# A change to a kernel

A Trainium2 kernel in raw Bass. Each change is traced through the code before it is run; then its result is given, and at the end why.

## The inputs

From the reference program:

~~~python
kernel_name = 'mk_perceiver_d2_seqx_r8_c82c2b'
~~~

The reference program's inputs, by name, type and shape:

~~~text
x: float32 [128, 32, 128]
ctx_768: float32 [128, 257, 96]
L0_xattn_Wq: float32 [128, 1024]
L0_xattn_Wk: float32 [96, 1024]
L0_xattn_Wv: float32 [96, 1024]
L0_xattn_Wo: float32 [1024, 128]
L0_xattn_bo: float32 [128]
L0_attn_Wq: float32 [128, 16, 64]
L0_attn_Wk: float32 [128, 16, 64]
L0_attn_Wv: float32 [128, 16, 64]
L0_attn_Wo: float32 [16, 64, 128]
L0_attn_proj: float32 [64, 64]
L0_attn_W1: float32 [128, 512]
L0_attn_b1: float32 [512]
L0_attn_W2: float32 [512, 128]
L0_attn_b2: float32 [128]
L0_attn_ln1_g: float32 [128]
L0_attn_ln1_b: float32 [128]
L0_attn_ln2_g: float32 [128]
L0_attn_ln2_b: float32 [128]
L0_ffn_gate_w: float32 [8, 128]
L0_ffn_w1: float32 [8, 128, 128]
L0_ffn_b1: float32 [8, 128]
L0_ffn_w2: float32 [8, 128, 128]
L0_ffn_b2: float32 [8, 128]
L0_ffn_w3: float32 [8, 128, 128]
L0_ffn_b3: float32 [8, 128]
L0_ffn_sw1: float32 [256, 128]
L0_ffn_sw2: float32 [256, 128]
L0_ffn_sw3: float32 [128, 256]
L1_xattn_q_w: float32 [128, 128]
L1_xattn_q_b: float32 [128]
L1_xattn_kv_w: float32 [96, 256]
L1_xattn_kv_b: float32 [256]
L1_xattn_proj_w: float32 [128, 128]
L1_xattn_proj_b: float32 [128]
L1_attn_Wq: float32 [128, 128]
L1_attn_Wk: float32 [128, 128]
L1_attn_Wv: float32 [128, 128]
L1_attn_Wo: float32 [128, 128]
L1_attn_bo: float32 [128]
L1_ffn_gate_w: float32 [32, 128]
L1_ffn_expert_gate: float32 [32, 64, 128]
L1_ffn_expert_up: float32 [32, 64, 128]
L1_ffn_expert_down: float32 [32, 128, 64]
L1_ffn_shared_gate_w: float32 [64, 128]
L1_ffn_shared_up_w: float32 [64, 128]
L1_ffn_shared_down_w: float32 [128, 64]
~~~

## The kernel

This version passes the check below. Parts that the changes do not touch are left out, as marked.

~~~python
from contextlib import ExitStack
import numpy as np
import concourse.bass as bass
from concourse import mybir
F32 = mybir.dt.float32
F32R = mybir.dt.float32r
ACT = mybir.ActivationFunctionType
ALU = mybir.AluOpType
AX = mybir.AxisListType
B, N, D = 128, 32, 128
P = 128
T = B * N // P
# ... lines 13 to 15 left out
H = 16
# ... lines 17 to 24 left out
E0, E1 = 8, 32
# ... lines 26 to 31 left out
        sb = lambda n, s: ctx.enter_context(nc.sbuf_tensor(n, s, F32))
# ... lines 33 to 35 left out
        self.half = sb("half", [P, 5, T])
# ... lines 37 to 41 left out
        self.ps = ctx.enter_context(nc.psum_tensor("ps", [P, 8, 512], F32))
    def sem(self, name):
        self.sems.append(self.nc.alloc_semaphore(name))
        return self.sems[-1]
# ... lines 46 to 70 left out
def split(nc, dve, hi, lo, src, count, n):
    nc.vector.tensor_copy(hi, src).then_inc(count, 1)
    dve.wait_ge(count, n + 1)
    return nc.vector.tensor_tensor(lo, src, hi.bitcast(F32), ALU.subtract)
def product(nc, out, left, right):
    nc.tensor.matmul(out, left[0], right[0], start=True, stop=False)
    nc.tensor.matmul(out, left[0], right[1], start=False, stop=False)
    return nc.tensor.matmul(out, left[1], right[0], start=False, stop=True)
# ... lines 79 to 81 left out
        sb = lambda n, s: ctx.enter_context(nc.sbuf_tensor(f"{name}_{n}", s, F32))
        sem = lambda n: k.sem(f"{name}_{n}")
        ps = k.ps
        scale = DH0 ** -0.5
# ... lines 86 to 124 left out
        out_mm, x_ok, last_ok = sem("out_mm"), sem("x_ok"), sem("last_ok")
# ... lines 126 to 517 left out
    sb = lambda n, size: ctx.enter_context(nc.sbuf_tensor(f"l1_{n}", size, F32))
# ... lines 519 to 527 left out
        sb = lambda n, s: ctx.enter_context(nc.sbuf_tensor(f"{name}_{n}", s, F32))
        sem = lambda n: k.sem(f"{name}_{n}")
        ps = k.ps
        scale = DH1 ** -0.5
# ... lines 532 to 553 left out
        ln, sh_ok, xn_ok, xt_mm, xt_sb = sem("ln"), sem("sh_ok"), sem("xn_ok"), sem("xt_mm"), sem("xt_sb")
# ... lines 555 to 558 left out
        lt_ok, last_ok, out_mm, x_ok = sem("lt_ok"), sem("last_ok"), sem("out_mm"), sem("x_ok")
# ... lines 560 to 875 left out
def performer_weights(nc, ctx, w):
# ... lines 877 to 880 left out
    bufs = {n: ctx.enter_context(nc.sbuf_tensor(f"enc_{n}", size, F32)) for n, size in sizes.items()}
    return bufs, [(bufs[n], w[n]) for n in sizes]
def stage_performer(nc, k, bufs, kept):
    dn = float(DH0) ** -0.25
    with ExitStack() as ctx:
        sb = lambda n, s: ctx.enter_context(nc.sbuf_tensor(f"enc_{n}", s, F32))
        ps = k.ps
# ... lines 888 to 891 left out
        with ExitStack() as att:
# ... lines 893 to 896 left out
            wide = sbr("wide", [P, 10, H * DH0])
            xs = sbr("xs", [P, T, 2, P])
            shift = sb("shift", [P, T])
            W_Q, W_DQ, W_K, W_DK, W_V = range(5)
            NG = T // 4
# ... lines 902 to 904 left out
            eq, ek = sb("eq", [P, 2, 1024]), sb("ek", [P, 1024])
# ... lines 906 to 922 left out
            NH = len(held)
            stored, back = [sem(f"stored{n}") for n in range(NH)], [sem(f"back{n}") for n in range(2)]
# ... lines 925 to 968 left out
            def _(pe):
# ... lines 970 to 1010 left out
                def scores():
# ... lines 1012 to 1089 left out
            def _(act):
                half = dn * 0.5 ** 0.5
                def step(t, j, has, turns):
# ... lines 1093 to 1102 left out
                    if has(0):
                        nc.scalar.activation(xr[:, j, :], at(k.x, t), ACT.Identity, bias=shift[:, bass.ds(t, 1)],
                                             scale=k.rstd[:, bass.ds(t, 1)]).then_inc(xr_ok, 1)
# ... lines 1106 to 1126 left out
                def normal(g):
                    if g > 1:
                        act.wait_ge(xt_mm, g - 1)
                    for n in (2, 3):
                        t = 4 * g + n
                        last = nc.scalar.activation(xn4[:, g % 2, n, :], k.x[:, t, :], ACT.Identity,
                                                    bias=shift[:, t:t + 1], scale=k.rstd[:, t:t + 1])
# ... lines 1134 to 1279 left out
        with ExitStack() as net:
            sb = lambda n, s: net.enter_context(nc.sbuf_tensor(f"net_{n}", s, F32))
            sem = lambda n: k.sem(f"net_{n}")
            PART = 4
            NG = T // PART
# ... lines 1285 to 1289 left out
            low, m = sb("low", [P, 2, 512]), sb("m", [P, 2, 512])
            hT = sb("hT", [P, 2, NF, 512])
            f4, neg_half, part = sb("f4", [P, 2, PART, D]), sb("neg_half", [P, PART]), sb("part", [P, 5, PART])
            f_mean, f_var, f_rstd, f_shift = [sb(n, [P, T]) for n in ("f_mean", "f_var", "f_rstd", "f_shift")]
            c_ok, xb_ok, half_set, p_ok, var_ok, root_ok, f_ok, fa_ok, g_ok, x_ok = [sem(n) for n in (
# ... lines 1295 to 1355 left out
            def _(dve):
# ... lines 1357 to 1398 left out
                def count_x(g):
                    dve.wait_ge(x_ok, g + 1)
                    nc.vector.nop(nofuse=True)
# ... lines 1402 to 1423 left out
                nc.vector.tensor_tensor(b1p[:, :], ps[:, Y_B, 0:NF], b1[:, :], ALU.add).then_inc(sum_ok, 1)
                dve.wait_ge(sum_ok, 1)
                nc.vector.tensor_scalar(up_bias[:, :], b1p[:, :], 1.0, None, ALU.add).then_inc(sum_ok, 1)
                nc.vector.tensor_scalar(down_bias[:, :], b1p[:, :], -1.0, None, ALU.mult).then_inc(sum_ok, 1)
                dve.wait_ge(w_mm, 2)
                nc.vector.tensor_tensor(row[:, :], rows[:, 1, :], ps[:, Y_B + 1, 0:D], ALU.subtract).then_inc(sum_ok, 1)
                dve.wait_ge(sum_ok, 4)
                nc.vector.tensor_tensor(row[:, :], row[:, :], rows[:, 2, :], ALU.add).then_inc(sum_ok, 1)
# ... lines 1432 to 1434 left out
            def _(act):
                rstd_act(nc, k, act, ln)
                def final(g, j):
                    act.wait_ge(f_ok, g + 1)
                    if g > 1:
                        act.wait_ge(x_ok, g - 1)
                    for n in range(PART):
                        t = PART * g + n
                        last = nc.scalar.activation(f4[:, j, n, :], res[:, t, :], ACT.Identity, bias=f_shift[:, t:t + 1],
                                                    scale=f_rstd[:, t:t + 1])
                    last.then_inc(fa_ok, 1)
                def turned(g, j):
                    act.wait_ge(tr_mm, g + 1)
                    nc.scalar.copy(nT[:, j, :], ps[:, T_B + j, :]).then_inc(tr_ok, 1)
                def below(g, c):
# ... lines 1450 to 1452 left out
                    nc.scalar.activation(low[:, c % 2, :], ps[:, U_B + c, :], ACT.Relu, bias=down_bias[:, c:c + 1],
                                         scale=-1.0).then_inc(low_ok, 1)
                def expo(g, c, reused):
# ... lines 1456 to 1458 left out
                    nc.scalar.activation(m[:, c % 2, :], low[:, c % 2, :], ACT.Exp, scale=-1.0).then_inc(m_ok, 1)
# ... lines 1460 to 1478 left out
            def _(pool):
                wide = [P, PART, D]
                def base(g, j):
                    pool.wait_ge(n_ok, PART * g + PART)
                    r, xs = part_of(res, g), part_of(k.x, g)
                    nc.gpsimd.tensor_tensor(r, n4[:, j, :, :], rows[:, 0:1, :].to_broadcast(wide),
# ... lines 1485 to 1487 left out
                    nc.gpsimd.tensor_tensor(r, r, row[:, None, :].to_broadcast(wide), ALU.add).then_inc(base_ok, 1)
                    nc.gpsimd.tensor_tensor(xs, xs, rows[:, 4:5, :].to_broadcast(wide), ALU.add).then_inc(xb_ok, 1)
                def step(g, j, has):
                    if has(1):
                        base(g + 1, 1 - j)
# ... lines 1493 to 1502 left out
                def added(g, j):
                    pool.wait_ge(fa_ok, g + 1)
                    n, xs = f4[:, j, :, :], part_of(k.x, g)
                    nc.gpsimd.tensor_tensor(n, n, rows[:, 3:4, :].to_broadcast(wide), ALU.mult).then_inc(g_ok, 1)
                    pool.wait_ge(g_ok, g + 1)
                    pool.wait_ge(xb_ok, g + 1)
                    nc.gpsimd.tensor_tensor(xs, n, xs, ALU.add).then_inc(x_ok, 1)
                nc.gpsimd.memset(neg_half[:, :], -0.5).then_inc(half_set, 1)
                pool.wait_ge(half_set, 1)
                base(0, 0)
# ... lines 1513 to 1516 left out
def ranked_mask(nc, dve, count, s, gt, eq, lower, mask, n, keep, base):
    shape = [P, T, n, n]
    mine, other = s[:, :, :, None].to_broadcast(shape), s[:, :, None, :].to_broadcast(shape)
    nc.vector.tensor_tensor(gt, other, mine, ALU.is_gt)
    nc.vector.tensor_tensor(eq, other, mine, ALU.is_equal).then_inc(count, 1)
    dve.wait_ge(count, base + 1)
    nc.vector.tensor_tensor(eq, eq, lower[:, None, :, :].to_broadcast(shape), ALU.mult).then_inc(count, 1)
    dve.wait_ge(count, base + 2)
    nc.vector.tensor_tensor(gt, gt, eq, ALU.add).then_inc(count, 1)
    dve.wait_ge(count, base + 3)
    nc.vector.tensor_reduce(mask, gt, AX.X, ALU.add).then_inc(count, 1)
    dve.wait_ge(count, base + 4)
    nc.vector.tensor_scalar(mask, mask, float(keep), None, ALU.is_lt).then_inc(count, 1)
    dve.wait_ge(count, base + 5)
def router_logits(nc, k, ctx, name, gate, gate_in, n_experts, logits, sb, sem):
    xn, xnT = sb("xn_r", [P, 2, D]), sb("xnT_r", [P, 2, P])
    xn_ok, xt_mm, xt_sb, lg_mm = sem("xn_ok_r"), sem("xt_mm_r"), sem("xt_sb_r"), sem("lg_mm")
    ps = k.ps
# ... lines 1535 to 1550 left out
    def scalar(act):
        with act.Fori(0, T // 2) as i:
            for j in range(2):
                act.wait_ge(xt_mm, 2 * i + j + 3)
                act.wait_ge(lg_mm, 2 * i + j + 1)
                nc.scalar.copy(xnT[:, j, :], ps[:, j, 0:P]).then_inc(xt_sb, 1)
# ... lines 1557 to 1563 stand in the diff
        sbr = lambda n, s: ctx.enter_context(nc.sbuf_tensor(f"m0_{n}", s, F32R))
        sem = lambda n: k.sem(f"m0_{n}")
        ps = k.ps
        gate, lower = sb("gate", [P, E0]), sb("lower", [P, E0, E0])
        w1, w2, w3 = sb("w1", [P, ED]), sb("w2", [P, ED]), sb("w3", [P, ED])
        bcols = sb("bcols", [P, 3, E0])
        sw12, sw3 = sb("sw12", [P, 4 * P]), sb("sw3", [P, 2, D])
        wide = sbr("wide", [P, 4, ED])
        xn4, xf = sb("xn4", [P, 2, 4, D]), sb("xf", [P, T, P])
        shift, mx = sb("shift", [P, T]), sb("mx", [P, T])
        lg = sb("lg", [P, T, E0])
        gt, eq, mask = sb("gt", [P, 4, E0, E0]), sb("eq", [P, 4, E0, E0]), sb("mask", [P, 4, E0])
        comb, ct, cb = sb("comb", [P, 2, 4, 2 * E0]), sb("ct", [2 * E0, 3, 512]), sb("cb", [P, 2, E0, 512])
# ... lines 1577 to 1583 stand in the diff
            sem(n) for n in "g_in w_in ln sh_set xv_ok xa_ok xt_mm xf_ok lg_mm st0 ex0_ok st ex_ok rk".split()]
        wh_ok, wl_ok, ba_ok, c_mm, c_ok, ct_ready = [sem(n) for n in "wh_ok wl_ok ba_ok c_mm c_ok ct_ready".split()]
# ... lines 1586 to 1594 stand in the diff
        turned_in = lambda g: xf[:, 4 * g:4 * g + 4, :].rearrange("p t q -> p (t q)")
        four = lambda b: ps[:, b, :].rearrange("p (t q) -> p t q", t=4)
        shared_no = lambda v: 2 * (v // UNITS) + SHARED.index(v % UNITS)
        is_shared = lambda v: v % UNITS in SHARED
        expert_no = lambda v: E0 * (v // UNITS) + v % UNITS - sum(s < v % UNITS for s in SHARED)
        unit_of = lambda n: [v for v in range(UNITS) if not is_shared(v)][n % E0] + UNITS * (n // E0)
        block = ctx.enter_context(nc.Block())
        @block.sync
        def _(sp):
            sp.dma_start(gate[:, :], w["gate"]).then_inc(g_in, 16)
            sp.dma_start(lower[:, :, :], w["lower"]).then_inc(g_in, 16)
            for dst, src in loads:
                sp.dma_start(dst[:], src).then_inc(w_in, 16)
            def spread(g):
                sp.wait_ge(ct_ok, g + 1)
# ... lines 1610 to 1616 stand in the diff
                                 src[None, :, :].to_broadcast([P, 2, 512])).then_inc(back[g % 2][n], 16)
            for g in range(NG):
                spread(g)
                if g == 1:
                    for dst, src in next_loads:
# ... lines 1622 to 1624 left out
        def _(pe):
            def route(g):
                pe.wait_ge(xf_ok, g + 1)
                for n in range(4):
                    t = 4 * g + n
                    last = nc.tensor.matmul(ps[:, L_B if g else FIRST_B, t * E0:t * E0 + E0], xf[:, t, :], gate[:, :],
                                            start=True, stop=True)
                last.then_inc(lg_mm, 1)
            def turn_gains(g, bank):
                pe.wait_ge(cb_ok, 2 * g + 2)
# ... lines 1635 to 1637 left out
                    pe.wait_ge(ct_ready, 1)
                if g > 2:
                    pe.wait_ge(x_ok, g - 2)
                pe.nop(nofuse=True)
                for n in range(4):
# ... lines 1643 to 1671 stand in the diff
                    c = SHARED.index(v % UNITS)
                    pe.wait_ge(sh_ok, shared_no(v) + 1)
                    if c == 0:
                        pe.wait_ge(ct_ok, min(g + 2, NG))
                        if g > 1:
                            pe.wait_ge(x_ok, g - 1)
                        pe.nop(nofuse=True)
                    for n in range(4):
                        last = nc.tensor.matmul(ps[:, ACC + g % 2, n * P:n * P + D], hh[:, v % 4, n * P:n * P + P],
                                                sw3[:, c, :], start=c + n == 0, stop=False)
                    last.then_inc(dn_mm, 1)
                else:
                    n = expert_no(v)
                    e = n % E0
                    pe.wait_ge(act_ok, v + 1)
                    if n > 1:
                        pe.wait_ge(y_ok, n - 1)
                    nc.tensor.matmul(ps[:, X2 + n % 2, :], w2[:, e * D:e * D + D], hh[:, v % 4, :],
                                     start=True, stop=True).then_inc(dn_mm, 1)
            def subtract_consts(g):
                if g == 0:
                    pe.wait_ge(ct_ready, 1)
                for n in range(4):
                    nc.tensor.matmul(ps[:, ACC + g % 2, n * P:n * P + D], ct[0:E0, g % 3, n * P:n * P + P], const_T[:, :],
                                     start=False, stop=False)
            def turn_back(g):
                pe.wait_ge(acc_ok, (E0 - 1) * (g + 1))
                for n in range(4):
                    last = nc.tensor.matmul(ps[:, ACC + g % 2, n * P:n * P + D], acc[:, g % 2, n * P:n * P + P], k.ident[:, :],
                                            start=False, stop=n == 3)
                last.then_inc(at_mm, 1)
            def consts():
                pe.wait_ge(ba_ok, 1)
                for e in range(E0):
                    last = nc.tensor.matmul(ps[:, ACC + 1, e * E0:e * E0 + E0], w2[:, e * D:e * D + D], b1_act[:, :],
                                            start=True, stop=True)
                last.then_inc(c_mm, 1)
            def turn_consts():
                pe.wait_ge(c_ok, 2)
                nc.tensor.transpose(ps[0:E0, ACC + 1, 0:P], const[:, :], k.ident[:, :]).then_inc(constT_mm, 1)
            pe.wait_ge(g_in, 32)
            for g in range(NG):
                if g > 1:
                    pe.wait_ge(xf_ok, g - 1)
                pe.wait_ge(xv_ok, g + 1)
                pe.wait_ge(xa_ok, g + 1)
                for n in range(4):
                    last = nc.tensor.transpose(ps[:, X_B + g % 2, n * P:n * P + P], xn4[:, g % 2, n, :], k.ident[:, :])
# ... lines 1720 to 1726 stand in the diff
            pe.wait_ge(w_in, LOADED)
            pe.wait_ge(wl_ok, 3)
            for v in range(0, NV, 2):
                g, i = v // UNITS, v % UNITS
                up(v)
                up(v + 1)
                if v == 2:
                    pe.wait_ge(st0, 2)
                    pe.wait_ge(st, 2)
# ... lines 1736 to 1742 left out
                if g == 0:
                    if i == 2:
                        turn_gains(1, ACC)
                        consts()
                    if i == 4:
                        turn_consts()
                if i == 8 and g < NG - 2:
                    turn_gains(g + 2, ACC + (g + 1) % 2)
            down(NV - 2)
            down(NV - 1)
# ... lines 1753 to 1755 left out
        def _(act):
            def normal(g):
                if g > 1:
                    act.wait_ge(xt_mm, g - 1)
                for n in (2, 3):
                    t = 4 * g + n
                    last = nc.scalar.activation(xn4[:, g % 2, n, :], k.x[:, t, :], ACT.Identity, bias=shift[:, t:t + 1],
                                                scale=k.rstd[:, t:t + 1])
                last.then_inc(xa_ok, 1)
            def turned(g):
                act.wait_ge(xt_mm, g + 1)
                nc.scalar.copy(xf[:, 4 * g:4 * g + 4, :], four(X_B + g % 2)).then_inc(xf_ok, 1)
            def weights_high():
                act.wait_ge(w_in, LOADED)
                for n, src in enumerate((w1, w3)):
# ... lines 1771 to 1776 stand in the diff
            def gains_out(g):
                act.wait_ge(ct_mm, g + 1)
                if g > 2:
# ... lines 1780 to 1805 stand in the diff
            normal(0)
            for g in range(NG):
                if g < NG - 1:
                    normal(g + 1)
                turned(g)
# ... lines 1811 to 1830 stand in the diff
                    nc.scalar.copy(const_T[:, :], ps[0:E0, ACC + 1, 0:P]).then_inc(ct_ready, 1)
                if v == 3:
                    gains_out(1)
                if i == 9 and g < NG - 2:
                    gains_out(g + 2)
                if i == 7 and g < NG - 1:
                    input_high(g + 1)
        @block.vector
        def _(dve):
            def normal(g):
                if g > 1:
                    dve.wait_ge(xt_mm, g - 1)
# ... lines 1843 to 1849 stand in the diff
                dve.wait_ge(lg_mm, t1 // 4)
                nc.vector.tensor_reduce(mx[:, t0:t1], logits, AX.X, ALU.max).then_inc(s, 1)
                dve.wait_ge(s, 1)
                nc.vector.tensor_tensor(lg[:, t0:t1, :], logits, mx[:, t0:t1, None].to_broadcast(broad),
                                        ALU.subtract).then_inc(s, 1)
            def scored(t0, t1, s, done):
                dve.wait_ge(done, 1)
                nc.vector.tensor_reduce(mx[:, t0:t1], lg[:, t0:t1, :], AX.X, ALU.add).then_inc(s, 1)
                dve.wait_ge(s, 3)
                nc.vector.reciprocal(mx[:, t0:t1], mx[:, t0:t1]).then_inc(s, 1)
# ... lines 1860 to 1901 stand in the diff
                                        ALU.subtract).then_inc(xl_ok, 1)
            def shared(v):
# ... lines 1904 to 1910 stand in the diff
                dve.wait_ge(dn_mm, v + 1)
                dve.wait_ge(g3_ok, n + 1)
                if e == 0:
                    if g > 1:
                        dve.wait_ge(at_mm, g - 1)
                    to = acc[:, g % 2, :]
                else:
                    m = n - g - 1
                    if m > 2:
                        dve.wait_ge(acc_ok, m - 2)
                    to = yb[:, m % 3, :]
                nc.vector.scalar_tensor_tensor(to, ps[:, X2 + n % 2, :], bcols[:, 1, e:e + 1], g3[:, n % 4, :], ALU.add,
                                               ALU.mult).then_inc(y_ok, 1)
            def out(g):
                dve.wait_ge(at_mm, g + 1)
                xg = k.x[:, 4 * g:4 * g + 4, :]
                nc.vector.tensor_tensor(xg, ps[:, ACC + g % 2, :].rearrange("p (t d) -> p t d", t=4), xg,
                                        ALU.add).then_inc(x_ok, 1)
            def count(g):
                dve.wait_ge(x_ok, g + 1)
                nc.vector.nop(nofuse=True)
                for t in range(4 * g, 4 * g + 4):
                    nc.vector.bn_stats(k.stats[:, t, :], k.x[:, t, :])
            def consts():
                dve.wait_ge(c_mm, 1)
                own = ps[:, ACC + 1, 0:E0 * E0].rearrange("p (e f) -> p e f", f=E0)
                for e in range(E0):
                    last = nc.vector.tensor_scalar(const[:, e:e + 1], own[:, e, e:e + 1], bcols[:, 1, e:e + 1],
                                                   bcols[:, 2, e:e + 1], ALU.add, ALU.mult)
                last.then_inc(c_ok, 2)
            rstd_dve(nc, k, dve, ln, EPS_LN)
            nc.vector.scalar_tensor_tensor(shift[:, :], k.mean[:, :], -1.0, k.rstd[:, :], ALU.mult,
                                           ALU.mult).then_inc(sh_set, 1)
            normal(0)
# ... lines 1945 to 2003 stand in the diff
                    m = n - g - 1
                    pool.wait_ge(y_ok, n + 1)
                    if m:
                        pool.wait_ge(acc_ok, m)
                    nc.gpsimd.tensor_tensor(acc[:, g % 2, :], acc[:, g % 2, :], yb[:, m % 3, :], ALU.add).then_inc(acc_ok, 1)
            def weights_low(n, src):
# ... lines 2010 to 2027 stand in the diff
    return bufs, [(b, w[n]) for b, (n, size) in zip(bufs, sizes)]
def moe1_weights(nc, ctx, w):
    cols = (E1 + 1) * I1
    sizes = {"wg": [P, cols], "wu": [P, cols], "wd": [P, E1 // 2 + 1, D], "gate": [P, E1], "lower": [P, 8, 8]}
    bufs = {n: ctx.enter_context(nc.sbuf_tensor(f"m1_{n}", size, F32)) for n, size in sizes.items()}
    loads = [(bufs[n], w[n]) for n in sizes]
    bufs["wide"] = ctx.enter_context(nc.sbuf_tensor("m1_wide", [P, 4, cols], F32R))
    return bufs, loads
def stage_alibi(nc, k, bufs, moe, next_loads):
    with ExitStack() as ctx:
        sb = lambda n, s: ctx.enter_context(nc.sbuf_tensor(f"al_{n}", s, F32))
        sem = lambda n: k.sem(f"al_{n}")
        ps = k.ps
        wq, wk, wv, wo, bo, alibi, hm4 = bufs
        wide, raw = moe["wide"], (moe["wg"], moe["wu"])
        HALF = wide.shape[-1] // 2
# ... lines 2044 to 2055 left out
        (ln, set_ok, xn_ok, xt_mm, xt_sb, kq_mm, kq_ok, v_mm, v_ok, kbd_ok, bo_ok, s_mm, mx_ok, sub_ok, exp_ok, pt_ok,
         o_mm, rec_ok, o_ok, at_mm, at_ok, wo_mm, x_ok) = [sem(n) for n in (
             "ln set_ok xn_ok xt_mm xt_sb kq_mm kq_ok v_mm v_ok kbd_ok bo_ok s_mm mx_ok sub_ok exp_ok pt_ok "
             "o_mm rec_ok o_ok at_mm at_ok wo_mm x_ok").split()]
# ... lines 2060 to 2078 left out
        def part(n):
# ... lines 2080 to 2086 left out
        def _(pe):
            def scores(t):
                pe.wait_ge(sub_ok, t + 1)
                pe.nop(nofuse=True)
# ... lines 2091 to 2096 left out
                pe.nop(nofuse=True)
# ... lines 2098 to 2110 left out
            def values(t, j):
                pe.wait_ge(pt_ok, t + 1)
                pe.wait_ge(v_ok, t + 2)
                pe.nop(nofuse=True)
# ... lines 2115 to 2120 left out
            def step(t, j, has):
                if has(1):
                    scores(t + 1)
                if has(-1):
                    pe.wait_ge(o_ok, t)
                    pe.wait_ge(x_ok, t)
                    nc.tensor.transpose(ps[:, X_B, A_AT:A_AT + P], o[:, :, :].rearrange("p h d -> p (h d)"),
                                        k.ident[:, :]).then_inc(at_mm, 1)
# ... lines 2129 to 2135 left out
                elif not has(0):
# ... lines 2137 to 2150 left out
        def _(act):
            def normal(t):
                nc.scalar.activation(xn[:, :], at(k.x, t), ACT.Identity, bias=shift[:, bass.ds(t, 1)],
                                     scale=k.rstd[:, bass.ds(t, 1)]).then_inc(xn_ok, 1)
            def step(t, j, has):
                if has(3):
                    act.wait_ge(xt_mm, t + 4)
                if has(-1):
                    act.wait_ge(at_mm, t)
                    nc.scalar.copy(aT[:, :], ps[:, X_B, A_AT:A_AT + P]).then_inc(at_ok, 1)
                if has(3):
                    nc.scalar.copy(xnT[:, 1 - j, :], ps[:, X_B, 0:P]).then_inc(xt_sb, 1)
                if has(1):
                    act.wait_ge(v_mm, t + 2)
                    nc.scalar.copy(va[:, 1 - j, :, 0:DH1],
                                   ps[:, V_B, 0:P].rearrange("p (h d) -> p h d", h=H)).then_inc(v_ok, 1)
                if has(2):
                    act.wait_ge(kq_mm, t + 3)
                    nc.scalar.copy(kq[:, :, :], ps[:, KQ_B, 0:2 * P].rearrange("p (a q) -> p a q", a=2)).then_inc(kq_ok, 1)
# ... lines 2170 to 2174 left out
                if not has(4) and has(0):
                    m, cols = part(t + 4 - T)
                    if t == T - 4:
                        act.wait_ge(next_in, 16 * len(next_loads))
                    nc.scalar.copy(wide[:, 2 * m, cols], raw[m][:, cols]).then_inc(wh_ok, 1)
# ... lines 2180 to 2234 left out
        def _(pool):
            def step(t, j, has):
                if has(2):
                    pool.wait_ge(kq_ok, t + 3)
                    shape = [P, SEQ, HG, N]
# ... lines 2240 to 2250 left out
def stage_moe1(nc, k, bufs, out_dram, comb_d):
    NX, NG, NCH, RANK_OPS = E1 + 1, T // 4, E1 // 2 + 1, 14
    NV, TURN_AT, LAG = NG * NCH, 10, 2
    BLOCKS = [(0, 2), (2, 6), (6, 12), (12, NCH)]
    with ExitStack() as ctx:
        sb = lambda n, s: ctx.enter_context(nc.sbuf_tensor(f"m1_{n}", s, F32))
        sbr = lambda n, s: ctx.enter_context(nc.sbuf_tensor(f"m1_{n}", s, F32R))
        sem = lambda n: k.sem(f"m1_{n}")
        ps = k.ps
        wd, wide, gate, lower = [bufs[n] for n in ("wd", "wide", "gate", "lower")]
        xs = sbr("xs", [P, T, 2, P])
# ... lines 2262 to 2267 left out
        gt, eq = sb("gt", [P, 4, 8, 8]), sb("eq", [P, 4, 8, 8])
        comb, ct, cb = sb("comb", [P, T, NX]), sb("ct", [NX, 512]), sb("cb", [P, NCH, 512])
        sg, hh = sb("sg", [P, 2, 512]), sb("hh", [P, 3, 512])
        (ln, sh_ok, xv_ok, xa_ok, xt_mm, xf_ok, xh_ok, xl_ok, lg_mm, sg_sc, ones_ok, rk) = [sem(n) for n in (
            "ln sh_ok xv_ok xa_ok xt_mm xf_ok xh_ok xl_ok lg_mm sg_sc ones_ok rk").split()]
        (g_mm, u_mm, sg_ok, hh_ok, h_ok, dn_mm, cb_ok, ct_mm, ct_ok, ct_out, x_ok, stored) = [sem(n) for n in (
            "g_mm u_mm sg_ok hh_ok h_ok dn_mm cb_ok ct_mm ct_ok ct_out x_ok stored").split()]
        back = [sem(f"back{n}") for n in range(len(BLOCKS))]
        GU_B, CT_B, ACC = 0, 4, 6
        X_B, L_B, FIRST_B = 0, 2, 5
        turned_in = lambda g: xf[:, 4 * g:4 * g + 4, :]
# ... lines 2279 to 2379 left out
        def _(act):
            def normal(g):
                if g > 1:
                    act.wait_ge(xt_mm, g - 1)
                for n in (2, 3):
                    t = 4 * g + n
                    last = nc.scalar.activation(xn4[:, g % 2, n, :], k.x[:, t, :], ACT.Identity, bias=shift[:, t:t + 1],
                                                scale=k.rstd[:, t:t + 1])
# ... lines 2388 to 2424 left out
        def _(dve):
# ... lines 2426 to 2431 left out
            def low(g):
                dve.wait_ge(xh_ok, g + 1)
                nc.vector.tensor_tensor(group(1, g), turned_in(g), group(0, g).bitcast(F32),
                                        ALU.subtract).then_inc(xl_ok, 1)
            def rank(g, part):
                base = RANK_OPS * g
# ... lines 2438 to 2441 left out
                elif part == 1:
                    mine = gs[:, :, :, None].to_broadcast([P, 4, 8, 8])
                    other = gs[:, :, None, :].to_broadcast([P, 4, 8, 8])
# ... lines 2445 to 2498 left out
            def out(g):
                dve.wait_ge(dn_mm, NCH * g + NCH)
                xg = k.x[:, 4 * g:4 * g + 4, :]
# ... lines 2502 to 2529 left out
        def _(pool):
            def high(g):
                pool.wait_ge(xf_ok, g + 1)
                nc.gpsimd.tensor_copy(group(0, g), turned_in(g)).then_inc(xh_ok, 1)
            def weigh(v, g, c):
                rows, n = rows_of(c), block_of(c)
                pool.wait_ge(hh_ok, v + 1)
                pool.wait_ge(back[n], 16 * (3 if n == len(BLOCKS) - 1 else 2) * (g + 1))
                if v and (c == 0 or c == NCH - 1):
                    pool.wait_ge(h_ok, v)
                h = hh[0:rows, v % 3, :]
                nc.gpsimd.tensor_tensor(h, h, cb[0:rows, c, :], ALU.mult).then_inc(h_ok, 1)
# ... lines 2542 to 2563 left out
def layout(v):
# ... lines 2565 to 2605 left out
    lower = np.broadcast_to(np.tril(np.ones((8, 8), f), -1), (P, 8, 8))
# ... lines 2607 to 2630 left out
def kernel(**inputs):
# ... lines 2632 to 2639 left out
    kept = nc.dram_tensor("kept", (T, P, H * DH0), F32, kind="Internal").ap()
# ... lines 2641 to 2644 left out
~~~

## The check

Each version is built for the chip and then run in the instruction-level simulator with its race detector on. The run must end, and the outputs must be finite and agree with the reference within bounds. A version can fail by a data race, a semaphore race, a deadlock, NaN or inf, wrong values, a read of memory that it has not written, or a refusal by the build. The simulator fills memory that was never written with NaN and refuses most reads of bytes that still belong to an earlier tile.

## Change 1, to the kernel above

~~~diff
--- before.py
+++ after.py
@@ -1557,7 +1557,7 @@
     return tensor, vector, scalar, lg_mm
 def stage_moe0(nc, k, w, next_loads, gains_d):
     ED, NG, UNITS = E0 * D, T // 4, 10
-    NV, RANK_OPS = NG * UNITS, 5
+    NV, RANK_OPS = NG * UNITS, 7
     SHARED = (4, 9)
     with ExitStack() as ctx:
         sb = lambda n, s: ctx.enter_context(nc.sbuf_tensor(f"m0_{n}", s, F32))
@@ -1577,7 +1577,7 @@
         b1_act, const, const_T = sb("b1_act", [P, E0]), sb("const", [P, E0]), sb("const_T", [E0, D])
         sw_wide, xg = sbr("sw_wide", [P, 2, 4 * P]), sbr("xg", [P, 2, 2, 512])
         xh_ok, xl_ok = sem("xh_ok"), sem("xl_ok")
-        xw, xs = sb("xw", [P, 4, 512]), sbr("xs", [P, 4, 2, 512])
+        scaled = sb("scaled", [P, 3, 2, 512])
         hh, g3 = sb("hh", [P, 4, 512]), sb("g3", [P, 4, 512])
         yb, acc = sb("yb", [P, 3, 512]), sb("acc", [P, 2, 512])
         (g_in, w_in, ln, sh_set, xv_ok, xa_ok, xt_mm, xf_ok, lg_mm, st0, ex0_ok, st, ex_ok, rk) = [
@@ -1586,9 +1586,9 @@
         constT_mm, next_in = sem("constT_mm"), sem("next_in")
         cb_ok, ct_mm, ct_ok, ct_out = sem("cb_ok"), sem("ct_mm"), sem("ct_ok"), sem("ct_out")
         back = [[sem(f"back{j}{n}") for n in range(4)] for j in range(2)]
-        (xw_ok, hi_ok, lo_ok, g_mm, u_mm, act_ok, g3_ok, sh_ok, dn_mm, y_ok, acc_ok, at_mm, x_ok) = [sem(n) for n in (
-            "xw_ok hi_ok lo_ok g_mm u_mm act_ok g3_ok sh_ok dn_mm y_ok acc_ok at_mm x_ok").split()]
-        H1, X3, X2, ACC = 0, 2, 4, 6
+        (sc_ok, g_mm, u_mm, act_ok, g3_ok, sh_ok, dn_mm, y_ok, acc_ok, at_mm, x_ok) = [sem(n) for n in (
+            "sc_ok g_mm u_mm act_ok g3_ok sh_ok dn_mm y_ok acc_ok at_mm x_ok").split()]
+        UP, X2, ACC = 0, 4, 6
         X_B, L_B, FIRST_B = 0, X2 + 1, X2
         loads = [(w1, w["w1"]), (w3, w["w3"]), (bcols, w["bcols"]), (sw12, w["sw12"]), (w2, w["w2"]), (sw3, w["sw3"])]
         LOADED = 16 * len(loads)
@@ -1610,7 +1610,7 @@
                 sp.dma_start(gains_d[0:E0, 512 * g:512 * g + 512], ct[E0:2 * E0, g % 3, :]).then_inc(ct_out, 16)
                 sp.wait_ge(ct_out, 16 * g + 16)
                 if g > 1:
-                    sp.wait_ge(xw_ok, E0 * (g - 1))
+                    sp.wait_ge(sc_ok, E0 * (g - 1))
                 for n in range(4):
                     src = gains_d[2 * n:2 * n + 2, 512 * g:512 * g + 512]
                     sp.dma_start(cb[:, g % 2, 2 * n:2 * n + 2, :],
@@ -1643,29 +1643,23 @@
                     last = nc.tensor.transpose(ps[0:2 * E0, bank, n * P:n * P + P], comb[:, g % 2, n, :], k.ident[:, :])
                 last.then_inc(ct_mm, 1)
             def up(v):
-                g, b = v // UNITS, v % 2
+                g, b = v // UNITS, UP + 2 * (v % 2)
                 if v > 1:
-                    pe.wait_ge(act_ok, v - 1)
                     if is_shared(v - 2):
                         pe.wait_ge(sh_ok, shared_no(v - 2) + 1)
                     else:
-                        pe.wait_ge(g3_ok, expert_no(v - 2) + 1)
-                if is_shared(v):
-                    c = SHARED.index(v % UNITS)
+                        pe.wait_ge(sc_ok, expert_no(v - 2) + 1)
+                if v % UNITS == 0:
                     pe.wait_ge(xl_ok, g + 1)
                     pe.nop(nofuse=True)
-                    for half, done in ((0, g_mm), (1, u_mm)):
-                        at_c = (2 * half + c) * P
-                        product(nc, ps[:, 2 * half + b, :], [sw_wide[:, m, at_c:at_c + P] for m in range(2)],
-                                [xg[:, g % 2, m, :] for m in range(2)]).then_inc(done, 1)
-                else:
-                    n = expert_no(v)
-                    e = n % E0
-                    pe.wait_ge(lo_ok, n + 1)
-                    pe.nop(nofuse=True)
-                    for half, done in ((0, g_mm), (1, u_mm)):
-                        product(nc, ps[:, 2 * half + b, :], [wide[:, 2 * half + m, e * P:e * P + P] for m in range(2)],
-                                [xs[:, n % 4, m, :] for m in range(2)]).then_inc(done, 1)
+                for half, done in ((0, g_mm), (1, u_mm)):
+                    if is_shared(v):
+                        at_c = (2 * half + SHARED.index(v % UNITS)) * P
+                        left = [sw_wide[:, m, at_c:at_c + P] for m in range(2)]
+                    else:
+                        at_e = expert_no(v) % E0 * P
+                        left = [wide[:, 2 * half + m, at_e:at_e + P] for m in range(2)]
+                    product(nc, ps[:, b + half, :], left, [xg[:, g % 2, m, :] for m in range(2)]).then_inc(done, 1)
             def down(v):
                 g = v // UNITS
                 if is_shared(v):
@@ -1720,7 +1714,7 @@
                 last.then_inc(xt_mm, 1)
                 if g:
                     route(g - 1)
-                if g == 3:
+                if g == 4:
                     turn_gains(0, ACC)
             route(NG - 1)
             pe.wait_ge(xf_ok, NG)
@@ -1771,6 +1765,7 @@
                     nc.scalar.copy(wide[:, 2 * n, :], src[:, :]).then_inc(wh_ok, 1)
                 nc.scalar.copy(sw_wide[:, 0, :], sw12[:, :]).then_inc(wh_ok, 1)
             def input_high(g):
+                act.wait_ge(xf_ok, g + 1)
                 if g > 1:
                     act.wait_ge(u_mm, UNITS * (g - 1))
                 nc.scalar.copy(xg[:, g % 2, 0, :], turned_in(g)).then_inc(xh_ok, 1)
@@ -1780,26 +1775,21 @@
                     act.wait_ge(ct_out, 16 * g - 32)
                     act.wait_ge(dn_mm, UNITS * (g - 2) + 3)
                 nc.scalar.copy(ct[:, g % 3, :], ps[0:2 * E0, ACC + max(g - 1, 0) % 2, :]).then_inc(ct_ok, 1)
-            def high(n):
-                act.wait_ge(xw_ok, n + 1)
-                if n > 3:
-                    act.wait_ge(u_mm, unit_of(n - 4) + 1)
-                nc.scalar.copy(xs[:, n % 4, 0, :], xw[:, n % 4, :]).then_inc(hi_ok, 1)
             def activated(v):
-                act.wait_ge(g_mm, v + 1)
                 if v > 3:
                     act.wait_ge(dn_mm, v - 3)
-                from_up = ps[:, H1 + v % 2, :]
                 if is_shared(v):
-                    nc.scalar.activation(hh[:, v % 4, :], from_up, ACT.Silu).then_inc(act_ok, 1)
+                    act.wait_ge(g_mm, v + 1)
+                    nc.scalar.activation(hh[:, v % 4, :], ps[:, UP + 2 * (v % 2), :], ACT.Silu).then_inc(act_ok, 1)
                 else:
                     n = expert_no(v)
                     e = n % E0
-                    nc.scalar.activation(hh[:, v % 4, :], from_up, ACT.Silu, bias=bcols[:, 0, e:e + 1]).then_inc(act_ok, 1)
-                    act.wait_ge(u_mm, v + 1)
+                    act.wait_ge(sc_ok, n + 1)
+                    nc.scalar.activation(hh[:, v % 4, :], scaled[:, n % 3, 0, :], ACT.Silu,
+                                         bias=bcols[:, 0, e:e + 1]).then_inc(act_ok, 1)
                     if n > 3:
                         act.wait_ge(y_ok, n - 3)
-                    nc.scalar.activation(g3[:, n % 4, :], ps[:, X3 + v % 2, :], ACT.Identity,
+                    nc.scalar.activation(g3[:, n % 4, :], scaled[:, n % 3, 1, :], ACT.Identity,
                                          bias=bcols[:, 2, e:e + 1]).then_inc(g3_ok, 1)
             rstd_act(nc, k, act, ln)
             act.wait_ge(sh_set, 1)
@@ -1811,20 +1801,17 @@
                 if g == 1:
                     act.wait_ge(st0, 2)
                     nc.scalar.activation(lg[:, 0:4, :], lg[:, 0:4, :], ACT.Exp).then_inc(ex0_ok, 1)
+                if g == 0:
+                    input_high(0)
                 if g == 2:
                     weights_high()
-                if g == 4:
+                if g == 5:
                     gains_out(0)
-            high(0)
-            high(1)
             act.wait_ge(st, 2)
             nc.scalar.activation(lg[:, 4:T, :], lg[:, 4:T, :], ACT.Exp).then_inc(ex_ok, 1)
-            input_high(0)
             nc.scalar.activation(b1_act[:, :], bcols[:, 0, :], ACT.Silu).then_inc(ba_ok, 1)
             for v in range(NV):
                 g, i = v // UNITS, v % UNITS
-                if v + 2 < NV and not is_shared(v + 2):
-                    high(expert_no(v + 2))
                 activated(v)
                 if v == 5:
                     act.wait_ge(constT_mm, 1)
@@ -1843,7 +1830,6 @@
                 for n in (0, 1):
                     last = normalise(nc, k, xn4[:, g % 2, n, :], 4 * g + n)
                 last.then_inc(xv_ok, 1)
-            shape = [P, 4, E0, E0]
             def centred(t0, t1, bank, s):
                 broad = [P, t1 - t0, E0]
                 logits = ps[:, bank, t0 * E0:t1 * E0].rearrange("p (t e) -> p t e", e=E0)
@@ -1860,42 +1846,37 @@
                 dve.wait_ge(s, 4)
                 nc.vector.tensor_tensor(lg[:, t0:t1, :], lg[:, t0:t1, :],
                                         mx[:, t0:t1, None].to_broadcast([P, t1 - t0, E0]), ALU.mult).then_inc(s, 1)
-            def rank(g, part):
-                base = RANK_OPS * g
+            shape = [P, 4, E0, E0]
+            def compared(g):
+                if g == 0:
+                    dve.wait_ge(st0, 5)
+                    dve.wait_ge(g_in, 32)
+                elif g == 1:
+                    dve.wait_ge(st, 5)
                 scores = lg[:, 4 * g:4 * g + 4, :]
-                if part == 0:
-                    if g == 0:
-                        dve.wait_ge(st0, 5)
-                        dve.wait_ge(g_in, 32)
-                    elif g == 1:
-                        dve.wait_ge(st, 5)
-                    mine, other = scores[:, :, :, None], scores[:, :, None, :]
-                    nc.vector.tensor_tensor(gt[:, :, :, :], other.to_broadcast(shape), mine.to_broadcast(shape),
-                                            ALU.is_gt).then_inc(rk, 1)
-                    nc.vector.tensor_tensor(eq[:, :, :, :], other.to_broadcast(shape), mine.to_broadcast(shape),
-                                            ALU.is_equal).then_inc(rk, 1)
-                elif part == 1:
-                    dve.wait_ge(rk, base + 2)
-                    nc.vector.tensor_tensor(eq[:, :, :, :], eq[:, :, :, :], lower[:, None, :, :].to_broadcast(shape),
-                                            ALU.mult).then_inc(rk, 1)
-                elif part == 2:
-                    dve.wait_ge(rk, base + 3)
-                    nc.vector.tensor_tensor(gt[:, :, :, :], gt[:, :, :, :], eq[:, :, :, :], ALU.add).then_inc(rk, 1)
-                elif part == 3:
-                    dve.wait_ge(rk, base + 4)
-                    nc.vector.tensor_reduce(mask[:, :, :], gt[:, :, :, :], AX.X, ALU.add).then_inc(rk, 1)
-                else:
-                    dve.wait_ge(rk, base + 5)
-                    if g > 1:
-                        dve.wait_ge(ct_mm, g - 1)
-                    nc.vector.tensor_scalar(comb[:, g % 2, :, 0:E0], mask[:, :, :], 2.0, 1.0, ALU.is_lt,
-                                            ALU.subtract).then_inc(cb_ok, 1)
-                    nc.vector.scalar_tensor_tensor(comb[:, g % 2, :, E0:2 * E0], mask[:, :, :], 2.0, scores, ALU.is_lt,
-                                                   ALU.mult).then_inc(cb_ok, 1)
-            def low(n):
-                dve.wait_ge(hi_ok, n + 1)
-                nc.vector.tensor_tensor(xs[:, n % 4, 1, :], xw[:, n % 4, :], xs[:, n % 4, 0, :].bitcast(F32),
-                                        ALU.subtract).then_inc(lo_ok, 1)
+                mine, other = scores[:, :, :, None], scores[:, :, None, :]
+                nc.vector.tensor_tensor(gt[:, :, :, :], other.to_broadcast(shape), mine.to_broadcast(shape),
+                                        ALU.is_gt).then_inc(rk, 1)
+                nc.vector.tensor_tensor(eq[:, :, :, :], other.to_broadcast(shape), mine.to_broadcast(shape),
+                                        ALU.is_equal).then_inc(rk, 1)
+            def kept(g):
+                dve.wait_ge(rk, RANK_OPS * g + RANK_OPS)
+                if g > 1:
+                    dve.wait_ge(ct_mm, g - 1)
+                nc.vector.tensor_scalar(comb[:, g % 2, :, 0:E0], mask[:, :, :], 2.0, 1.0, ALU.is_lt,
+                                        ALU.subtract).then_inc(cb_ok, 1)
+                nc.vector.scalar_tensor_tensor(comb[:, g % 2, :, E0:2 * E0], mask[:, :, :], 2.0, lg[:, 4 * g:4 * g + 4, :],
+                                               ALU.is_lt, ALU.mult).then_inc(cb_ok, 1)
+            def scale(v):
+                n = expert_no(v)
+                g, e = n // E0, n % E0
+                dve.wait_ge(back[g % 2][e // 2], 16 * (g // 2) + 16)
+                dve.wait_ge(u_mm, v + 1)
+                if n > 2:
+                    dve.wait_ge(g3_ok, n - 2)
+                b = UP + 2 * (v % 2)
+                nc.vector.tensor_tensor(scaled[:, n % 3, :, :], ps[:, b:b + 2, :],
+                                        cb[:, g % 2, e, None, :].to_broadcast([P, 2, 512]), ALU.mult).then_inc(sc_ok, 1)
             def input_low(g):
                 dve.wait_ge(xh_ok, g + 1)
                 nc.vector.tensor_tensor(xg[:, g % 2, 1, :], turned_in(g), xg[:, g % 2, 0, :].bitcast(F32),
@@ -1904,7 +1885,7 @@
                 dve.wait_ge(act_ok, v + 1)
                 dve.wait_ge(u_mm, v + 1)
                 h = hh[:, v % 4, :]
-                nc.vector.tensor_tensor(h, ps[:, X3 + v % 2, :], h, ALU.mult).then_inc(sh_ok, 1)
+                nc.vector.tensor_tensor(h, ps[:, UP + 2 * (v % 2) + 1, :], h, ALU.mult).then_inc(sh_ok, 1)
             def weighed(v):
                 n = expert_no(v)
                 g, e = n // E0, n % E0
@@ -1945,59 +1926,56 @@
             for g in range(NG - 1):
                 normal(g + 1)
                 if g == 1:
+                    input_low(0)
                     centred(0, 4, FIRST_B, st0)
                 if g == 2:
                     scored(0, 4, st0, ex0_ok)
-                    rank(0, 0)
-                    rank(0, 1)
+                    compared(0)
                 if g == 3:
-                    for part in (2, 3, 4):
-                        rank(0, part)
-            low(0)
-            low(1)
+                    kept(0)
             centred(4, T, L_B, st)
             scored(4, T, st, ex_ok)
             for v in range(NV):
                 g, i = v // UNITS, v % UNITS
-                if v % 2 == 0:
-                    for m in (v + 2, v + 3):
-                        if m < NV and not is_shared(m):
-                            low(expert_no(m))
                 if is_shared(v):
                     shared(v)
+                else:
+                    scale(v)
                 if v > 1 and not is_shared(v - 2):
                     weighed(v - 2)
-                if i == 2 and g == 0:
-                    input_low(0)
                 if i == 8 and g < NG - 1:
                     input_low(g + 1)
                 if i == 4 and g:
                     out(g - 1)
                 if i == 5 and g:
                     count(g - 1)
-                if g == 0:
-                    if i == 0:
-                        rank(1, 0)
-                        rank(1, 1)
-                    if i == 1:
-                        for part in (2, 3, 4):
-                            rank(1, part)
-                    if i == 3:
-                        consts()
-                if 2 < i < 8 and g < NG - 2:
-                    rank(g + 2, i - 3)
+                if v == 0:
+                    compared(1)
+                if v == 2:
+                    kept(1)
+                if v == 3:
+                    consts()
+                if i == 2 and g < NG - 2:
+                    compared(g + 2)
+                if i == 7 and g < NG - 2:
+                    kept(g + 2)
             weighed(NV - 2)
             out(NG - 1)
             count(NG - 1)
         @block.gpsimd
         def _(pool):
-            def weigh(n):
-                g, e = n // E0, n % E0
-                pool.wait_ge(xf_ok, g + 1)
-                pool.wait_ge(back[g % 2][e // 2], 16 * (g // 2) + 16)
-                if n > 3:
-                    pool.wait_ge(lo_ok, n - 3)
-                nc.gpsimd.tensor_tensor(xw[:, n % 4, :], turned_in(g), cb[:, g % 2, e, :], ALU.mult).then_inc(xw_ok, 1)
+            def ranked(g):
+                base = RANK_OPS * g
+                pool.wait_ge(rk, base + 2)
+                nc.gpsimd.tensor_tensor(eq[:, :, :, :], eq[:, :, :, :], lower[:, None, :, :].to_broadcast([P, 4, E0, E0]),
+                                        ALU.mult).then_inc(rk, 1)
+                pool.wait_ge(rk, base + 3)
+                nc.gpsimd.tensor_tensor(gt[:, :, :, :], gt[:, :, :, :], eq[:, :, :, :], ALU.add).then_inc(rk, 1)
+                for n, at_n in ((4, 4), (2, 5)):
+                    pool.wait_ge(rk, base + at_n)
+                    nc.gpsimd.tensor_tensor(gt[:, :, :, 0:n], gt[:, :, :, 0:n], gt[:, :, :, n:2 * n], ALU.add).then_inc(rk, 1)
+                pool.wait_ge(rk, base + 6)
+                nc.gpsimd.tensor_tensor(mask[:, :, :], gt[:, :, :, 0], gt[:, :, :, 1], ALU.add).then_inc(rk, 1)
             def summed(n):
                 g, e = n // E0, n % E0
                 if e:
@@ -2010,18 +1988,20 @@
                 pool.wait_ge(wh_ok, n + 1)
                 nc.gpsimd.tensor_tensor(wide[:, 2 * n + 1, :], src[:, :], wide[:, 2 * n, :].bitcast(F32),
                                         ALU.subtract).then_inc(wl_ok, 1)
+            ranked(0)
             for n, src in enumerate((w1, w3)):
                 weights_low(n, src)
             pool.wait_ge(wh_ok, 3)
             nc.gpsimd.tensor_tensor(sw_wide[:, 1, :], sw12[:, :], sw_wide[:, 0, :].bitcast(F32),
                                     ALU.subtract).then_inc(wl_ok, 1)
-            for n in range(4):
-                weigh(n)
             for v in range(NV + 3):
-                if v + 4 < NV and not is_shared(v + 4) and expert_no(v + 4) > 3:
-                    weigh(expert_no(v + 4))
+                g, i = v // UNITS, v % UNITS
                 if v > 2 and not is_shared(v - 3):
                     summed(expert_no(v - 3))
+                if v == 0:
+                    ranked(1)
+                if i == 4 and g < NG - 2:
+                    ranked(g + 2)
 def alibi_weights(nc, ctx, w):
     sizes = [(n, [P, D]) for n in ("wq", "wk", "wv", "wo", "bo")] + [("alibi", [P, H, N]), ("hm4", [P, HG])]
     bufs = [ctx.enter_context(nc.sbuf_tensor(f"al_{n}", size, F32)) for n, size in sizes]
~~~

### Trace

1. The hunks in order:
- `RANK_OPS` goes 5 → 7.
- `xw` and `xs` go; `scaled [P,3,2,512]` comes.
- `xw_ok/hi_ok/lo_ok` go; `sc_ok` comes. Banks become `UP`=0..3, `X2`=4,5, `ACC`=6,7.
- SP `spread` waits on `sc_ok`.
- PE `up` feeds every unit from `xg`. `turn_gains(0)` moves to g==4.
- ACT: `input_high` waits `xf_ok` and `input_high(0)` moves early. `high` goes, `activated` reads `scaled`, `gains_out(0)` moves to g==5.
- DVE: `rank` becomes `compared` and `kept`. `scale` is new, `low` goes, `input_low(0)` is earlier.
- Pool: `weigh` goes, `ranked` is new.

2. Constants. T=32, NG=8, UNITS=10, NV=80, E0=8. Space per partition loses 8192+16384 bytes and gains 12288, so it shrinks.

3. Count on `rk`. `compared` adds 2. `ranked` adds 1 (eq·lower), 1 (gt+eq), 2 (the n=4 and n=2 folds) and 1 (mask), total 7. The Pool waits are base+2, +3, +4, +5, +6, and `kept` waits 7g+7. Each dependent Pool instruction waits on its producer, as the Trainium skill's GPSIMD page asks where cores could differ. The fold adds 0:4 with 4:8, then 0:2 with 2:4, then columns 0 and 1: all eight terms, exact small integers. The mask operands are [P,4,8] on each side, all in SBUF.

4. Could `rk` mix increments from two groups, or `gt/eq` be overwritten early? DVE order is compared(0) at g=2, kept(0) at g=3, compared(1) at v=0, kept(1) at v=2, then compared(2) in the same trip, kept(2) at v=7, compared(3) at v=12. `kept(g)` always waits 7g+7 before `compared(g+1)` increments. All Pool reads are done by then, and no increment is ambiguous. `mask` crosses engines: Pool rewrites it only after rk reaches base+6 of the next group, which follows the next `compared`, behind `kept` in the strict FIFO of DVE. `lower` is covered by `dve.wait_ge(g_in, 32)` before the increments that Pool waits on.

5. Prologue.
- ACT g=0 does `turned(0)` and then `input_high(0)`, which waits xf_ok 1, its own copy. DVE g=1 `input_low(0)` waits xh_ok 1, then `centred` waits lg_mm 1, from `route(0)` in PE g=1. That trip needs xv_ok 2 and xa_ok 2, both issued in trip 0.
- Pool starts with `ranked(0)` and waits rk 2 from DVE g=2; `weights_low` comes after. Only `pe.wait_ge(wl_ok, 3)` needs that, before the unit loop.
- DVE g=3 runs `normal(4)` first, then `kept(0)` gives cb_ok 2. PE g=4 turns the gains after transposes that need xv_ok 5, already given. ACT g=5 waits ct_mm 1. No cycle.

6. PSUM in `up`. v=0 uses banks 0,1; v=1 uses 2,3. Banks 0,1 held the input transposes, and `pe.wait_ge(xf_ok, NG)` closes that reuse. up(2) waits sc_ok 1. The `act_ok` wait went away: does ACT still read those banks? For experts it reads `scaled` only. For a shared unit ACT reads the lower bank, but DVE `shared` waits `act_ok` v+1 before it raises `sh_ok`, and up(v+2) waits that `sh_ok`. Both banks are free.

7. `scale` reads `ps[:, b:b+2, :]` after u_mm v+1. The gate product precedes the up product on PE, whose matmuls complete in program order, so one wait covers both banks. Of the `UP` banks, PE may meanwhile write only the other pair. PSUM gives one tensor input and `cb` is SBUF; the shape is [P,2,512] throughout. Reading several banks in one instruction is listed as allowed on trn2.

8. Ring `scaled`, three slots. n=3 rewrites slot 0 after g3_ok 1. ACT issues Silu then Identity for n=0, and its FIFO makes `g3_ok` cover both reads. For n=63 (v=78), g3_ok ≥ 61 covers n=60, same slot. ACT reads after sc_ok n+1.

9. `cb`. scale(0) waits back[0][0] 16; group 2 waits 32. spread(2) waits sc_ok 8, all of group 0. spread(7) waits 48, through group 5, the previous owner of slot 1. The full multiple of 16 is awaited, on a semaphore per slot and piece.

10. `xg` now serves all units. Group g waits xl_ok g+1 at its first unit, and later units follow in PE order. `input_high(2)` waits u_mm 10, so all group 0 products have read slot 0. `input_low(2)` follows through xh_ok 3. Group 7 waits u_mm 60, the end of group 5.

11. Steady-state deadlock question. PE at even v issues up(v), up(v+1), and the left-out lines hold the calls of `down`. up(v+1) needs unit v-1 evacuated, which DVE does in trip v-1. DVE trip v does scale(v), then weighed(v-2). Its dn_mm v-1 can come once PE has passed up(v+1), which is not waiting on DVE trip v. Trip 2: weighed(0) now stands ahead of `kept(1)`, and PE's turn_gains(1) waits cb_ok 4. That needs down(0) before turn_gains(1). The lines between are left out, yet the `st0/st` waits that free banks 4,5 stand right before them, so nothing printed contradicts that order.

12. Trips 3 to 5. `consts` on DVE at v=3 waits c_mm from PE v=2. PE v=4 `turn_consts` waits c_ok 2. ACT v=3 `gains_out(1)` waits ct_mm 2. ACT v=5 waits constT_mm. down(4) waits ct_ok 2, already given at v=3.

13. Middle and end. In group g Pool reaches `ranked(g+2)` at i=4 after the sum for i=1, whose product DVE made at i=3; `compared(g+2)` was at i=2. `kept` at i=7 precedes PE's turn at i=8 and ACT's `gains_out` at i=9. up at the next group's start needs DVE's i=8 `input_low`, fed by ACT i=7. Pool trips 80..82 have g=8 and skip `ranked`. Groups 6 and 7 rank nothing.

14. Values. Multiplying the product by a per-token gain equals multiplying the input first, since tokens lie on the free axis. Biases are still added after it, so the constant correction still matches. The split of `xg` into high and low keeps the same three-term product.

15. Weighing. No certain fault was met. The riskiest new access is the two-bank read with the `scaled` ring, closed by `dve.wait_ge(u_mm, v + 1)`, `dve.wait_ge(g3_ok, n - 2)` and PE's `sc_ok` wait. The left-out calls of `down` near v=2 leave a small risk of deadlock. The forecast is a pass.

Verdict before the run: it passes the check (chance of passing: 87 in 100).

### Result

The version passed the check. It also gave the right result on a Trainium2 chip.

## Why change 1 passed

A near version failed with a data race:

~~~text
RaceCondition: Single-core race (core 0)
READ(m0_xf) without proper synchronization with prior op WRITE(m0_xf) which is Activation instruction #1503, but this READ is only synchronized with Activation instructions through #1500.
Prior Instruction I-8260 : ACT TensorCopy wait:S[m0_xt_mm]>=1 out=[dt.float32@m0_xf_set:[[4096, 128], [1, 512]]] in=[dt.float32@ps_set:[[4096, 128], [1, 512]]]  update:S[m0_xf_ok]++1
Current Instruction I-8261 : ACT TensorCopy out=[dt.float32r@m0_xg_set:[[2048, 128], [1, 512]]] in=[dt.float32@m0_xf_set:[[4096, 128], [1, 512]]]  update:S[m0_xh_ok]++1
~~~

From that version to this one:

~~~diff
--- before.py
+++ after.py
@@ -1766,4 +1766,5 @@
                 nc.scalar.copy(sw_wide[:, 0, :], sw12[:, :]).then_inc(wh_ok, 1)
             def input_high(g):
+                act.wait_ge(xf_ok, g + 1)
                 if g > 1:
                     act.wait_ge(u_mm, UNITS * (g - 1))
~~~

The easiest place to break is the moved `input_high(0)`. It now stands right behind `turned(0)` on ACT: one copy writes `xf[:, 0:4, :]` and the next reads it through `turned_in(0)`. At its old place it followed `act.wait_ge(st, 2)`. DVE raises `st` only after its wait on `lg_mm`, which PE raises after waits on `xf_ok`, so the old read was ordered by a chain of semaphores. The move loses that chain.

The new `act.wait_ge(xf_ok, g + 1)` replaces it. For g = 0 the copy in `turned(0)` must have completed and raised `xf_ok` to 1 before the read is issued.

The near version lacks only this line. Its message names the pair: I-8260, waiting on `m0_xt_mm` >= 1 and updating `m0_xf_ok`, is the copy of `turned(0)`. I-8261, with no wait, reads `m0_xf` into `m0_xg`. ACT is the engine of both, and the checker does not accept queue order there.

That rule comes from the message. The Trainium skill's VectorE page points the same way: it measures a stale same-engine read for a ScalarE accumulator output used as the next op's `scale`, and says AWS's compiler wants a semaphore for such reads. A plain copy pair on ScalarE, like this one, is not measured there, and the near version on a chip is not run.

The trace in hindsight. The forecast was right. Step 5 holds the deciding fact: `input_high(0)`, "which waits xf_ok 1, its own copy". It used the wait only to rule out a cycle and never said that the line orders a read after a write on one engine. The last step named the two-bank read and the `scaled` ring as riskiest instead; their waits do close them. Step 11 rested on the left-out calls of `down` near v=2. The pass settles that doubt about a deadlock, as it does the order of `kept(1)` behind `weighed(0)`.

To carry over. When an instruction is moved up to stand directly behind its producer on the same ScalarE queue, list the waits it used to follow and check that one remains that proves the producer complete, on the producer's own semaphore or through a chain of semaphores, or that an explicit drain stands between, since the checker does not take queue order for completion.
